# A change to a kernel

A Trainium2 kernel in raw Bass. Each change is traced through the code before it is run; then its result is given, and at the end why.

## The inputs

The reference program's inputs, by name, type and shape:

~~~text
x: float32 [8, 100, 512]
ctx_2048: float32 [8, 361, 512]
mask_BxSxS2_ff0: float32 [8, 100, 361]
L0_xattn_decay: float32 []
L0_xattn_W_in: float32 [512, 512]
L0_xattn_b_in: float32 [512]
L0_xattn_W_out: float32 [512, 512]
L0_xattn_b_out: float32 [512]
L0_xattn_gamma: float32 [512]
L0_xattn_beta: float32 [512]
L0_ffn_w1: float32 [2048, 512]
L0_ffn_w2: float32 [512, 2048]
L0_ffn_gamma: float32 [512]
L1_xattn_wq: float32 [512, 512]
L1_xattn_bq: float32 [512]
L1_xattn_wk: float32 [512, 512]
L1_xattn_bk: float32 [512]
L1_xattn_wv: float32 [512, 512]
L1_xattn_bv: float32 [512]
L1_xattn_wo: float32 [512, 512]
L1_xattn_bo: float32 [512]
L1_ffn_gate_w: float32 [8, 512]
L1_ffn_gate_b: float32 [8]
L1_ffn_bias: float32 [8]
L1_ffn_w1: float32 [8, 352, 512]
L1_ffn_b1: float32 [8, 352]
L1_ffn_w2: float32 [8, 512, 352]
L1_ffn_b2: float32 [8, 512]
~~~

## The kernel

This version passes the check below. Parts that the changes do not touch are left out, as marked.

~~~python
from contextlib import ExitStack
import concourse.bass as bass
from concourse import mybir
ALU = mybir.AluOpType
ACT = mybir.ActivationFunctionType
AX = mybir.AxisListType
F32 = mybir.dt.float32
F32R = mybir.dt.float32r
BF16 = mybir.dt.bfloat16
FP8 = mybir.dt.float8e4
I32 = mybir.dt.int32
B, S, D = 8, 100, 512
T = 361
P = 128
KC = D // P
NT = 3
TC = -(-T // NT)
# ... lines 18 to 24 stand in the diff
WP = D * FF // P // NW
E, EH = 8, 352
EC = 118
# ... lines 28 to 35 left out
def block_kernel(nc, x, ctxT, mask, decay, win, b_in, wout, b_out, gamma0, beta0, w1, w2, gammaf,
                 wq, bq, wk, bk, wv, bv, wo, bo, gate_w, gate_b, gate_bias, ew1, eb1, ew2, out):
    with ExitStack() as whole:
        def sb(stack, name, shape, dt=F32):
            return stack.enter_context(nc.sbuf_tensor(name, shape, dt))
        sems = {}
        def sem(name):
            if name not in sems:
# ... lines 44 to 52 stand in the diff
        slots_in = nc.dram_tensor("slots_in", [NBLK * P, ZW], F32, kind="Internal").ap()
        sums_out = nc.dram_tensor("sums_out", [B * S + P, D], F32, kind="Internal").ap()
        swo_dram = nc.dram_tensor("wo_scales", [D], F32, kind="Internal").ap()
        CT = sb(whole, "CT", [P, B, KC * TP])
        VS = sb(whole, "VS", [P, B * NT * VW])
        XR = sb(whole, "XR", [P, B, D])
        ident = sb(whole, "ident", [P, P])
        identb = sb(whole, "identb", [P, P], BF16)
        ones = sb(whole, "ones", [P, P])
        before = sb(whole, "before", [P, P])
        zeros = sb(whole, "zeros", [P, ZW // 2])
        cols = sb(whole, "cols", [P, 48])
        ps = whole.enter_context(nc.psum_tensor("ps", [P, 8, 512], F32))
        def vs(b):
            return VS[:, bass.ds(b * (NT * VW), NT * VW)]
# ... lines 68 to 93 left out
        cw, krow = h[:, 0:TP], h[:, TP:2 * TP]
        junk = [h[:, (2 + i) * TP:(2 + i) * TP + T] for i in range(3)]
        summ, boutB = xq[0:B, :], y[0:B, :]
        a.close()
        def stage(i):
            at = 2 * NT * VW + (i % NW) * WP
            return VS[:, at:at + WP]
        bb = ExitStack()
# ... lines 102 to 116 stand in the diff
        oQT = sb(bb, "oQT", [P, KC, S], BF16)
        g2 = sb(bb, "g2", [P, D])
        xq2b = sb(bb, "xq2b", [P, D], BF16)
        xq2T = oQT
        xbo = sb(bb, "xbo", [P, D])
        y2 = sb(bb, "y2", [P, D])
        sxB = sb(bb, "sxB", [P, S])
        t1 = sb(bb, "qt", [P, KC, S])
        swqB, bqB = sb(bb, "swqB", [P, KC, S]), sb(bb, "bqB", [P, KC, S])
        bvB, boB, swoB = sb(bb, "bvB", [P, D]), sb(bb, "boB", [P, D]), sb(bb, "swoB", [P, D])
        wqT = sb(bb, "wqT", [P, 2, KC, D], BF16)
        wsm = sb(bb, "wsm", [P, 4, 2, KC])
        bqS = sb(bb, "bqS", [P, KC])
        st6b, mvb = sb(bb, "st6b", [P, 6]), sb(bb, "mvb", [P, 2])
# ... lines 131 to 136 stand in the diff
        rsc = sb(cc, "rsc", [P, 2, B])
        gwT, gbB = sb(cc, "gwT", [P, KC, E]), sb(cc, "gbB", [P, 2, E])
        sc, sc2, cand = (sb(cc, n_, [P, B, E]) for n_ in ("sc", "sc2", "cand"))
        hot = sb(cc, "hot", [P, 3, B, E])
        best = sb(cc, "best", [P, 2, B])
        first_ = sb(cc, "first", [P, 2, B])
# ... lines 143 to 158 left out
        def batches(eng, body):
            body(0, 0, 0, True, False)
            with eng.Fori(0, B // 2 - 1) as it:
                body(it * 2 + 1, 1, it, False, False)
                body(it * 2 + 2, 0, it + 1, False, False)
            body(B - 1, 1, B // 2 - 1, False, True)
# ... lines 165 to 175 left out
        def block_expert(engine, s):
            return nc.values_load(blk_x[0:1, bass.ds(s, 1)], engines=[engine], min_val=0, max_val=E - 1,
                                  skip_runtime_bounds_check_because="it is a count held to E - 1 when made")
        def chain(eng, name, per):
            class Chain:
                def turn(self, t):
                    self.base, self.k = t * per, 0
                def __call__(self, ins, by_itself=False):
                    self.k += 1
                    ins.then_inc(sem(name), 1)
                    if by_itself:
                        alone(eng, (name, self.base + self.k))
                    else:
                        eng.wait_ge(sem(name), self.base + self.k)
# ... lines 190 to 208 stand in the diff
            eng.sem_inc(sem("gone_on"), 1)
        block = whole.enter_context(nc.Block())
        @block.sync
        def _(sp):
# ... lines 213 to 215 left out
            sp.dma_start(CT[:, 0, :], ctxT[0]).then_inc(sem("ctx_in0"), 16)
# ... lines 217 to 220 left out
            for b in range(1, B):
                sp.dma_start(CT[:, b, :], ctxT[b]).then_inc(sem(f"ctx_in{b}"), 16)
# ... lines 223 to 229 left out
            for t, src in ((gamma0B, gamma0), (beta0B, beta0), (gammafB, gammaf)):
                sp.dma_start(t[0:S, :], src.partition_broadcast(S)).then_inc(sem("vec_in"), 16)
# ... lines 232 to 235 left out
            for i in range(NBLK // 4):
                sp.dma_start(slots_in[i * 4 * P:(i + 1) * 4 * P].rearrange("(p r) (q c) -> p (r q) c", r=4, q=2),
                             zeros[:].unsqueeze(1).to_broadcast([P, 8, ZW // 2])).then_inc(sem("slots_zero"), 16)
# ... lines 239 to 241 left out
            with sp.Fori(0, B) as b:
                sp.wait_ge(sem("summ_used"), after(b))
                sp.dma_start(summB[0:S], summ_dram[b].partition_broadcast(S)).then_inc(sem("summ_in"), 16)
            sp.wait_ge(sem("a_done"), 4)
            sp.dma_start(wst[:, 0], wq).then_inc(sem("wqo_in"), 16)
            sp.dma_start(wst[:, 1], wo).then_inc(sem("wqo_in"), 16)
            sp.dma_start(bqS[:], bq).then_inc(sem("wqo_in"), 16)
            for t, src in ((bvB, bv), (boB, bo)):
                sp.dma_start(t[0:S, :], src.partition_broadcast(S)).then_inc(sem("bvo_in"), 16)
            sp.wait_ge(sem("wscale"), 1)
            sp.dma_start(swo_dram.rearrange("(j p) -> p j", p=P), wsm[:, 1, 1, :], allow_slow_non_contiguous=True)\
              .then_inc(sem("scratch_out"), 16)
            sp.wait_ge(sem("scratch_out"), 32)
            sp.dma_start(swoB[0:S, :], swo_dram.partition_broadcast(S)).then_inc(sem("bvo_in"), 16)
# ... lines 256 to 290 stand in the diff
            sp.dma_start(gwT[:], gate_w).then_inc(sem("c_in"), 16)
            sp.dma_start(gbB[0:S, 0, :], gate_b.partition_broadcast(S)).then_inc(sem("c_in"), 16)
            sp.dma_start(gbB[0:S, 1, :], gate_bias.partition_broadcast(S)).then_inc(sem("c_in"), 16)
# ... lines 294 to 308 left out
        def _(g):
            n = [0]
            def step(ins):
                n[0] += 1
                ins.then_inc(sem("pool_setup"), 1)
                g.wait_ge(sem("pool_setup"), n[0])
# ... lines 315 to 324 left out
            def rsqrt(dst, src, tmp, eps, tag, count, width=1):
                g.tensor_scalar(tmp, src, eps, None, ALU.add).then_inc(sem(tag + "_t"), 1)
# ... lines 327 to 332 left out
            def norms(b):
                g.wait_ge(sem("x1"), after(b))
                g.tensor_tensor(xb[0:S], XR[0:S, b, :], beta0B[0:S], ALU.add).then_inc(sem("xb"), 1)
                alone(g, ("mvA", b * 2 + 1))
                rsqrt(tk[0:S, 1:2], mv[0:S, 1:2], tk[0:S, 0:1], LN_EPS, "rsA", b * 3 + 1).then_inc(sem("rsA"), 1)
                alone(g, ("mvA", b * 2 + 2))
                rsqrt(tk[0:S, 3:4], mv[0:S, 1:2], tk[0:S, 2:3], LN_EPS, "rsA", b * 3 + 2).then_inc(sem("rsF"), 1)
                alone(g, ("rsF", b + 1))
                g.tensor_scalar(tk[0:S, 4:5], mv[0:S, 1:2], tk[0:S, 3:4], tk[0:S, 3:4], ALU.mult, ALU.mult)\
                 .then_inc(sem("msF"), 1)
                alone(g, ("msF", b + 1))
                rsqrt(tk[0:S, 6:7], tk[0:S, 4:5], tk[0:S, 5:6], RMS_EPS, "rsA", b * 3 + 3).then_inc(sem("rms"), 1)
                alone(g, ("rms", b + 1))
                g.tensor_tensor(tk[0:S, 7:8], tk[0:S, 3:4], tk[0:S, 6:7], ALU.mult).then_inc(sem("uscale"), 1)
            def body(b, last):
                alone(g, ("h_round", b + 1), ("t2", after(b * 2)))
                g.tensor_scalar(hq[0:S, FF // 2:], h[0:S, FF // 2:], -MAGIC, 1.0, ALU.add, ALU.mult)\
# ... lines 350 to 373 stand in the diff
            def with_bo(b):
                g.wait_ge(sem("x3"), after(b))
                g.tensor_tensor(xbo[0:S], XR[0:S, b, :], boB[0:S], ALU.add).then_inc(sem("xbo"), 1)
            def body(b, j, u, first, last):
                if not first:
# ... lines 379 to 386 stand in the diff
            with_bo(B - 1)
            g.wait_ge(sem("xbo"), B)
            g.tensor_copy(cols[:, 20:21], cols[:, 1:2]).then_inc(sem("b_done"), 1)
# ... lines 390 to 411 left out
            for t in range(NBLK):
# ... lines 413 to 416 left out
                g.indirect_dma_start(sums_out, bass.IndirectOffsetOnAxis(backI[:, t:t + 1], 0), yb[:, t % 2, :], None,
                                     bounds_check=B * S + P - 1, compute_op=ALU.add).then_inc(sem(f"y_out{t % 2}"), 16)
        @block.scalar
        def _(act):
# ... lines 421 to 424 left out
            act.copy(wkH[:].rearrange("p k n -> p (k n)"), stage(0)).then_inc(sem("wkvH"), 1)
            act.wait_ge(sem("stage_in1"), 16)
            act.copy(wvH[:].rearrange("p k n -> p (k n)"), stage(1)).then_inc(sem("wkvH"), 1)
            act.wait_ge(sem("consts"), 1)
            def high_context(b):
                act.copy(cxH[:].rearrange("p k t -> p (k t)"), CT[:, b, :]).then_inc(sem("cxH"), 1)
            for w in range(2):
# ... lines 432 to 443 left out
                for c in range(NW):
                    act.activation(stage(2 + c), stage(2 + c), ACT.Identity, bias=cols[:, C_MAGIC:C_MAGIC + 1],
                                   scale=wsc[:, w, 2:3]).then_inc(sem("w_round"), 1)
            def body(b, last):
                for m in range(KC):
                    if m == KC - 1:
                        act.wait_ge(sem("t1"), after(b + 1))
                        act.copy(xqT[:].rearrange("p k s -> p (k s)"), ps[:, 6, 0:KC * S // 2].bitcast(BF16))\
                           .then_inc(sem("xqT"), 1)
                    alone(act, ("k_mm", b * KC + m + 1))
                    act.activation(CT[:, b, m * TP:(m + 1) * TP], ps[:, m % 2, 0:TP], ACT.Identity,
                                   bias=biases[:, 1, m:m + 1]).then_inc(sem("k_copied"), 1)
                act.wait_ge(sem("dq1"), b + 1)
                act.wait_ge(sem("hq0"), after(b))
                act.wait_ge(sem("hq1"), after(b))
                for m in range(4):
                    act.wait_ge(sem("g1"), after(b * 4 + m + 1))
                    act.activation(h[0:S, m * 512:(m + 1) * 512], ps[0:S, 2 + m, :], ACT.Gelu,
                                   scale=tk[0:S, 12:13]).then_inc(sem("gelu"), 1)
                for half in range(2):
                    act.wait_ge(sem("t2"), after(b * 2 + 1 + half))
                    act.copy(hqT[:, half * 8:half * 8 + 8, :].rearrange("p k s -> p (k s)"),
                             ps[:, 6 + half, 0:4 * S].bitcast(BF16)).then_inc(sem("hqT0"), 1)
                if not last:
                    alone(act, ("v_mm", after((b + 1) * NT)))
                    high_context(b + 1)
            passes(act, body)
            act.wait_ge(sem("hqT0"), after(2 * B))
            act.copy(cols[:, 21:22], cols[:, 0:1]).then_inc(sem("a_done"), 1)
            act.wait_ge(sem("a_done"), 4)
            act.wait_ge(sem("wscale"), 2)
            for w in range(2):
                for j in range(KC):
                    act.activation(wst[:, w, j, :], wst[:, w, j, :], ACT.Identity, bias=cols[:, C_MAGIC:C_MAGIC + 1],
                                   scale=wsm[:, 2, w, j:j + 1]).then_inc(sem("wq_round"), 1)
# ... lines 479 to 488 stand in the diff
                   .then_inc(sem("xq2T"), 1)
            def turned_o(b):
# ... lines 491 to 522 stand in the diff
            act.wait_ge(sem("b_done"), 4)
            for b in range(B):
                act.wait_ge(sem("z_t"), b + 1)
                act.copy(zT[:, b % 2].rearrange("p k s -> p (k s)"), ps[:, b % 2, 0:KC * S]).then_inc(sem("zT"), 1)
            act.wait_ge(sem("gap"), 1)
            act.activation(gate[0:S, 1], gate[0:S, 0], ACT.Exp).then_inc(sem("gap_exp"), 1)
            def step(s, j, u):
                if started(s):
                    act.wait_ge(sem("h_turned"), s)
                    act.copy(hTe[0:EC, 1 - j].rearrange("p c s -> p (c s)"), ps[0:EC, 5 - j, 0:3 * P])\
                       .then_inc(sem("hT"), 1)
                if within(s, 0):
                    act.wait_ge(sem("h_biased"), s + 1)
                    act.activation(hs[:, j, 0:EH], hb[:, j], ACT.Silu).then_inc(sem("h_act"), 1)
                if started(s):
                    act.wait_ge(sem("y_mm"), s)
                    if s > 2:
                        act.wait_ge(sem(f"y_out{1 - j}"), 16 * ((s - 1) // 2))
                    act.wait_ge(sem("x_taken"), s)
                    act.activation(yb[:, 1 - j], ps[:, 7 - j, :], ACT.Copy, scale=share[:, s - 1:s])\
                       .then_inc(sem("y_copied"), 1)
            act.wait_ge(sem("c_setup"), 8)
            blocks(step)
        @block.tensor
# ... lines 547 to 552 stand in the diff
                pe.matmul(ps[:, 5, w * NW:(w + 1) * NW], ones[:, :], asum[:, w, :], start=True, stop=True)\
                  .then_inc(sem("pe_once"), 1)
            pe.wait_ge(sem("kvw"), KC * B)
# ... lines 556 to 569 left out
            def keys(b, m):
                if m < 2:
                    pe.wait_ge(sem("v_copied"), after(b * NT))
# ... lines 573 to 581 left out
            def values(b, c):
                if c < 2:
                    pe.wait_ge(sem("k_copied"), after(b * KC + c + 3))
                else:
                    pe.wait_ge(sem("v_copied"), after(b * NT + 1))
                n = 0
                for cx, wt in ((cxH, wvH), (cxH, wvL), (cxL, wvH)):
                    for k in range(KC):
                        mm = pe.matmul(ps[0:TC, c % 2, :], cx[:, k, c * TC:(c + 1) * TC], wt[:, k, :],
                                       start=(n == 0), stop=(n == 3 * KC - 1))
                        n += 1
                mm.then_inc(sem("v_mm"), 1)
            def body(b, last):
# ... lines 595 to 602 left out
                mm.then_inc(sem("t1"), 1)
# ... lines 604 to 614 left out
                pe.wait_ge(sem("x2"), after(b))
                for half in range(2):
# ... lines 617 to 619 left out
                    mm.then_inc(sem("t2"), 1)
# ... lines 621 to 627 left out
            pe.wait_ge(sem("x2"), after(B))
            pe.matmul(ps[:, 0, 0:1], ones[:, :], ones[:, 0:1], start=True, stop=True).then_inc(sem("a_done"), 1)
            pe.wait_ge(sem("a_done"), 4)
            for i in range(8):
                w, k = divmod(i, KC)
# ... lines 633 to 639 left out
            def turn_rows(src, name, b):
                for k in range(KC):
                    mm = pe.transpose(ps[:, 7, k * S // 2:(k + 1) * S // 2].bitcast(BF16), src[0:S, k * P:(k + 1) * P],
                                      identb[0:S, 0:S])
# ... lines 644 to 714 stand in the diff
            pe.wait_ge(sem("x3"), after(B))
            pe.matmul(ps[:, 0, 0:1], ones[:, :], ones[:, 0:1], start=True, stop=True).then_inc(sem("b_done"), 1)
            pe.wait_ge(sem("b_done"), 4)
            pe.wait_ge(sem("experts_in"), 32 * E)
            pe.wait_ge(sem("c_in"), 64)
            for b in range(B + 1):
                if b < B:
                    pe.wait_ge(sem("z"), b + 1)
                    for k in range(KC):
                        mm = pe.transpose(ps[:, b % 2, k * S:(k + 1) * S], z[0:S, b, k * P:(k + 1) * P],
                                          ident[0:S, 0:S])
# ... lines 726 to 746 left out
            def step(s, j, u):
                if within(s, 0):
                    e = block_expert(mybir.EngineType.PE, s)
                    pe.wait_ge(sem("xT"), s + 1)
                    for k in range(KC):
                        mm = pe.matmul(ps[:, 2 + j, 0:EH], xT[:, j, k, :], CT[:, e, k * EH:(k + 1) * EH],
                                       start=(k == 0), stop=(k == KC - 1))
                    mm.then_inc(sem("h_mm"), 1)
                if started(s):
                    pe.wait_ge(sem("h_act"), s)
                    for c in range(3):
                        mm = pe.transpose(ps[0:EC, 5 - j, c * P:(c + 1) * P], hs[:, 1 - j, c * EC:(c + 1) * EC], ident[:, :])
                    mm.then_inc(sem("h_turned"), 1)
                if within(s, 1):
                    turn_x(s + 1, 1 - j, u + j)
                if started(s):
                    e = block_expert(mybir.EngineType.PE, s - 1)
                    pe.wait_ge(sem("hT"), s)
                    for c in range(3):
                        mm = pe.matmul(ps[:, 7 - j, :], hTe[0:EC, 1 - j, c, :], vs(e)[0:EC, c * D:(c + 1) * D],
                                       start=(c == 0), stop=(c == 2))
                    mm.then_inc(sem("y_mm"), 1)
# ... lines 769 to 772 left out
        def _(dve):
# ... lines 774 to 791 left out
            for b in range(B):
                dve.wait_ge(sem(f"ctx_in{b}"), 16)
                for k in range(KC):
# ... lines 795 to 797 left out
                    dve.tensor_tensor_reduce(out=junk[i % 3], in0=CT[:, b, k * TP:k * TP + T], in1=cw[:, 0:T],
                                             scale=1.0, scalar=0.0, op0=ALU.mult, op1=ALU.add,
                                             accum_out=kvw[:, k, b:b + 1]).then_inc(sem("kvw"), 1)
            def w_scale(w):
# ... lines 802 to 804 left out
                dve.reciprocal(wsc[:, w, 2:3], wsc[:, w, 1:2]).then_inc(sem("w_scale"), 1)
            def ternary(w):
                dst = (w1q, w2q)[w]
# ... lines 808 to 813 left out
            dve.tensor_tensor(xm[:], ps[:, 7, 0:KC * B].rearrange("p (k b) -> p k b", k=KC),
                              biases[:, 2, :].unsqueeze(2).to_broadcast([P, KC, B]), ALU.add).then_inc(sem("xm"), 1)
# ... lines 816 to 823 left out
            dve.tensor_tensor(summ, ps[0:B, 6, :], boutB, ALU.add).then_inc(sem("summ_ready"), 1)
# ... lines 825 to 835 left out
            def rows(b):
# ... lines 837 to 839 left out
                dve.scalar_tensor_tensor(out=y[0:S], in0=xr, scalar=rs0[0:S, bass.ds(b, 1)], in1=summB[0:S],
                                         op0=ALU.mult, op1=ALU.add).then_inc(sem("summ_used"), 1)
                dve.wait_ge(sem("summ_used"), after(b + 1))
# ... lines 843 to 849 left out
                dve.scalar_tensor_tensor(out=xr, in0=xq[0:S], scalar=tk[0:S, 1:2], in1=xb[0:S],
                                         op0=ALU.mult, op1=ALU.add).then_inc(sem("x1"), 1)
            def ffn_rows(b):
# ... lines 853 to 867 left out
                dve.wait_ge(sem("t1"), after(b))
                dve.tensor_scalar(xqb[0:S], xq[0:S], MAGIC, None, ALU.subtract).then_inc(sem("xqb"), 1)
                chr_.end()
            def body(b, last):
# ... lines 872 to 883 left out
                ch(dve.reciprocal(tk[0:S, 20:21], tk[0:S, 19:20]))
                ch(dve.tensor_scalar(tk[0:S, 21:22], tk[0:S, 20:21], QMAX, None, ALU.mult))
                dve.tensor_scalar(h[0:S, FF // 2:], h[0:S, FF // 2:], tk[0:S, 21:22], MAGIC, ALU.mult, ALU.add)\
                   .then_inc(sem("h_round"), 1)
                ch(dve.tensor_scalar(h[0:S, 0:FF // 2], h[0:S, 0:FF // 2], tk[0:S, 21:22], MAGIC, ALU.mult, ALU.add))
                dve.wait_ge(sem("t2"), after(b * 2))
                dve.tensor_scalar(hq[0:S, 0:FF // 2], h[0:S, 0:FF // 2], MAGIC, None, ALU.subtract)\
                   .then_inc(sem("hq0"), 1)
                for c in range(NT):
# ... lines 893 to 901 stand in the diff
                if not last:
                    ffn_rows(b + 1)
                dve.wait_ge(sem("g2"), after(b + 1))
                dve.scalar_tensor_tensor(out=xr, in0=ps[0:S, 7, :], scalar=tk[0:S, 22:23], in1=xr,
                                         op0=ALU.mult, op1=ALU.add).then_inc(sem("x2"), 1)
# ... lines 907 to 909 left out
            passes(dve, body)
            dve.wait_ge(sem("x2"), after(B))
            dve.tensor_copy(cols[:, 22:23], cols[:, 0:1]).then_inc(sem("a_done"), 1)
            dve.wait_ge(sem("a_done"), 4)
            ch = once
            dve.wait_ge(sem("wqo_in"), 48)
# ... lines 916 to 922 left out
            dve.reciprocal(wsm[:, 2], wsm[:, 1]).then_inc(sem("wscale"), 1)
            dve.wait_ge(sem("wqo_in"), 48)
            inv = float(HD) ** -0.5
            for m in range(KC):
                dve.tensor_scalar(swqB[:, m, :], ones[:, 0:S], wsm[:, 1, 0, m:m + 1], inv, ALU.mult, ALU.mult)
                ch(dve.tensor_scalar(bqB[:, m, :], ones[:, 0:S], bqS[:, m:m + 1], inv, ALU.mult, ALU.mult))
            for i in range(8):
                dve.wait_ge(sem("wq_round"), i + 1)
                dve.tensor_scalar(wstb[:, i // KC, i % KC, :], wst[:, i // KC, i % KC, :], MAGIC, None, ALU.subtract)\
                   .then_inc(sem("wq_b"), 1)
            for i in range(1, 8, 2):
# ... lines 934 to 1021 stand in the diff
            dve.wait_ge(sem("c_in"), 64)
            dve.wait_ge(sem("c_setup"), 8)
# ... lines 1024 to 1028 left out
            for b in range(B):
                dve.tensor_scalar(z[0:S, b, 0:D], XR[0:S, b, :], mvc[0:S, b, 0:1], rsc[0:S, 1, b:b + 1],
                                  ALU.subtract, ALU.mult).then_inc(sem("z"), 1)
            dve.wait_ge(sem("logit"), B)
            def over_b(v):
                return v.unsqueeze(1).to_broadcast([S, B, E])
# ... lines 1035 to 1050 left out
            dve.tensor_tensor(hot[0:S, 2], hot[0:S, 0], hot[0:S, 1], ALU.add).then_inc(sem("hot"), 1)
            dve.tensor_tensor(gate[0:S, 0], best[0:S, 1], best[0:S, 0], ALU.subtract).then_inc(sem("gap"), 1)
# ... lines 1053 to 1058 left out
            dve.tensor_tensor(z[0:S, :, D:D + E], cand[0:S], pick[0:S], ALU.add).then_inc(sem("shares"), 1)
# ... lines 1060 to 1087 left out
            def step(s, j, u):
                if within(s, 0):
                    e = block_expert(mybir.EngineType.DVE, s)
                    take_x(s, j, e)
                    alone(dve, ("h_mm", s + 1))
                    dve.tensor_tensor(hb[:, j], ps[:, 2 + j, 0:EH], b1B[:, e, :], ALU.add).then_inc(sem("h_biased"), 1)
                if within(s, 1):
                    copy_x(s + 1, 1 - j)
# ... lines 1096 to 1149 left out
~~~

## The check

Each version is built for the chip and then run in the instruction-level simulator with its race detector on. The run must end, and the outputs must be finite and agree with the reference within bounds. A version can fail by a data race, a semaphore race, a deadlock, NaN or inf, wrong values, a read of memory that it has not written, or a refusal by the build. The simulator fills memory that was never written with NaN and refuses most reads of bytes that still belong to an earlier tile.

## Change 1, to the kernel above

~~~diff
--- before.py
+++ after.py
@@ -18,7 +18,7 @@
 TP = 364
 HEADS, HD = 16, 32
 HPC = P // HD
-VW = HEADS * (HD + 1)
+VW = HEADS * HD
 FF = 2048
 FC = FF // P
 NW = 4
@@ -44,9 +44,9 @@
                 sems[name] = whole.enter_context(nc.semaphore(name))
             return sems[name]
         credited = ("g1", "g2", "gelu", "hq0", "hq1", "hqT0", "k_copied", "oQT", "oQb",
-                    "o_norm", "summ_used", "t1", "t2", "v_copied", "v_mm", "x1", "x2", "x3",
-                    *(f"{name}{r}" for name in ("exp", "masked", "p_copied", "p_turned", "pv", "score")
-                      for r in range(2)))
+                    "o_norm", "o_back", "oT_out", "summ_used", "t1", "t2", "v_copied", "v_mm", "x1", "x2", "x3",
+                    *(f"{name}{r}" for name in ("p_copied", "p_turned") for r in range(2)),
+                    *(f"{name}{r}" for name in ("exp", "masked", "score") for r in range(HPC)))
         def after(count):
             return count + 1
         summ_dram = nc.dram_tensor("summary_rows", [B, D], F32, kind="Internal").ap()
@@ -102,15 +102,12 @@
         staging = ExitStack()
         wst = sb(staging, "wst", [P, 2, KC, D])
         wstb = sb(staging, "wstb", [P, 2, KC, D], BF16)
-        staging.close()
-        KH = sb(bb, "KH", [P, KC, TP], F32R)
-        qH, qL = sb(bb, "qH", [P, KC, S], F32R), sb(bb, "qL", [P, KC, S], F32R)
-        K3 = sb(bb, "K3", [3 * HD, HEADS, TP], F32R)
-        q3 = sb(bb, "q3", [3 * HD, HEADS, S], F32R)
+        qn = sb(bb, "qn", [P, 2, KC, S])
         maskS = sb(bb, "maskS", [P, 2, T + 1])
-        sN = sb(bb, "sN", [P, 2, TP])
-        pE = sb(bb, "pE", [P, 2, NT * TC + 1])
-        pT = sb(bb, "pT", [P, 2, NT, S])
+        sN = sb(bb, "sN", [P, HPC, TP])
+        pE = sb(bb, "pE", [P, HPC, NT * TC + 1])
+        pT = sb(bb, "pT", [P, 2 * KC, NT, S])
+        sums, oTs = sb(bb, "sums", [P, 2, HEADS]), sb(bb, "oTs", [P, KC, S])
         nmx = sb(bb, "nmx", [P, HEADS])
         oN = sb(bb, "oN", [P, D])
         oQb = sb(bb, "oQb", [P, D], BF16)
@@ -131,6 +128,7 @@
         tb = sb(bb, "tb", [P, 24])
         rinv = sb(bb, "rinv", [P, HEADS])
         bb.close()
+        staging.close()
         cc = ExitStack()
         z, zT = sb(cc, "z", [P, B, ZW]), sb(cc, "zT", [P, 2, KC, S])
         st6c, mvc = sb(cc, "st6c", [P, B, 6]), sb(cc, "mvc", [P, B, 2])
@@ -190,19 +188,16 @@
                 def end(self):
                     assert self.k == per, (name, self.k)
             return Chain()
-        def head(i):
-            return i % KC, i // KC, i % KC * HPC + i // KC
-        TURN, MIX = 2, 3
+        TURN = 2
+        def groups_mixed(groups):
+            return groups + 2
         def behind(b, i, first):
             if i >= 0:
                 return b, i
             return None if first else (b - 1, i + HEADS)
-        def turn_done(eng, name, b, r):
-            for q in range(2):
-                eng.wait_ge(sem(f"{name}{q}"), after(b * 8 + 2 * r + 2))
-        def stacked(eng, b):
+        def read_by_heads(eng, b):
             for r in range(HPC):
-                eng.wait_ge(sem(f"kq_in{r}"), (b + 1) * 96)
+                eng.wait_ge(sem(f"score{r}"), after((b + 1) * KC))
         def alone(eng, *waits):
             for name, v in waits:
                 eng.wait_ge(sem(name), v)
@@ -256,35 +251,16 @@
             for j in range(2):
                 sp.dma_start(maskS[0:S, j, 0:T], mask[j]).then_inc(sem(f"mask_in{j}"), 16)
             def expert_loads(b, j, more):
-                stacked(sp, b)
+                read_by_heads(sp, b)
                 sp.dma_start(CT[:, b, 0:KC * EH], ew1[b]).then_inc(sem("experts_in"), 16)
-                sp.wait_ge(sem("o_norm"), after(b + 1))
+                sp.wait_ge(sem("mixed"), groups_mixed((b + 1) * KC))
                 sp.dma_start(vs(b)[0:EC, 0:3 * D], ew2[b]).then_inc(sem("experts_in"), 16)
                 if more:
                     sp.wait_ge(sem("mask_used"), b + 1)
                     sp.dma_start(maskS[0:S, j, 0:T], mask[b + 2]).then_inc(sem(f"mask_in{j}"), 16)
-            def stack(dst, parts, r):
-                for i, src in enumerate(parts):
-                    sp.dma_start(dst[i * HD:(i + 1) * HD, r::HPC, :].bitcast(F32), src[r * HD:(r + 1) * HD].bitcast(F32))\
-                      .then_inc(sem(f"kq_in{r}"), 16)
-            def stack_batch(b, first):
-                low = CT[:, b, :].bitcast(F32R).rearrange("p (k t) -> p k t", k=KC)
-                sp.wait_ge(sem("kL"), b + 1)
-                for r in range(HPC):
-                    if r == HPC - 1:
-                        sp.wait_ge(sem("q_ready"), b + 1)
-                        for q in range(HPC - 1):
-                            stack(q3, (qH, qL, qH), q)
-                    if not first:
-                        turn_done(sp, "score", b - 1, r)
-                    stack(K3, (KH, KH, low), r)
-                stack(q3, (qH, qL, qH), HPC - 1)
-            stack_batch(0, True)
-            stack_batch(1, False)
             with sp.Fori(0, B // 2 - 1) as it:
                 for j in range(2):
                     expert_loads(it * 2 + j, j, True)
-                    stack_batch(it * 2 + j + 2, False)
             expert_loads(B - 2, 0, False)
             expert_loads(B - 1, 1, False)
             sp.wait_ge(sem("b_done"), 4)
@@ -350,24 +326,14 @@
                  .then_inc(sem("hq1"), 1)
                 if not last:
                     norms(b + 1)
-                g.wait_ge(sem("v_copied"), after((b + 1) * NT))
-                g.tensor_copy(vs(b)[0:TC, :].rearrange("p (c h w) -> p c h w", c=NT, h=HEADS)[:, :, :, HD],
-                              ones[0:TC, 0:NT * HEADS].rearrange("p (c h) -> p c h", c=NT))\
-                 .then_inc(sem("v_ones"), 1)
             g.wait_ge(sem("vec_in"), 64)
             norms(0)
             passes(g, body)
             g.wait_ge(sem("hq1"), after(B))
-            g.wait_ge(sem("v_ones"), B)
             g.tensor_copy(cols[:, 20:21], cols[:, 0:1]).then_inc(sem("a_done"), 1)
             g.wait_ge(sem("a_done"), 4)
-            for i in range(2):
+            for i in range(HPC):
                 g.memset(pE[0:S, i, T:NT * TC + 1], 0.0).then_inc(sem("pool_setup"), 1)
-            def low_keys(b):
-                g.wait_ge(sem("kH"), b + 1)
-                g.tensor_tensor(CT[:, b, :].bitcast(F32R), CT[:, b, :],
-                                KH[:].rearrange("p k t -> p (k t)").bitcast(F32), ALU.subtract)\
-                 .then_inc(sem("kL"), 1)
             def rstd_b(b):
                 alone(g, ("mvB", b + 1))
                 rsqrt(tb[0:S, 1:2], mvb[0:S, 1:2], tb[0:S, 0:1], LN_EPS, "rsB_t", b + 1).then_inc(sem("rsB"), 1)
@@ -379,8 +345,6 @@
                     with_bo(b - 1)
                 if not last:
                     rstd_b(b + 1)
-                    low_keys(b + 1)
-            low_keys(0)
             rstd_b(0)
             g.wait_ge(sem("bvo_in"), 48)
             batches(g, body)
@@ -479,10 +443,6 @@
             for i in range(0, 8, 2):
                 act.wait_ge(sem("wq_t"), i + 1)
                 act.copy(wqT[:, i // KC, i % KC, :], ps[:, i, 0:D // 2].bitcast(BF16)).then_inc(sem("wqT_act"), 1)
-            def high_keys(b, first):
-                if not first:
-                    stacked(act, b - 1)
-                act.copy(KH[:].rearrange("p k t -> p (k t)"), CT[:, b, :]).then_inc(sem("kH"), 1)
             def turned_x(b):
                 act.wait_ge(sem("xq2_t"), b + 1)
                 act.copy(xq2T[:].rearrange("p k s -> p (k s)"), ps[:, 7, 0:KC * S // 2].bitcast(BF16))\
@@ -491,32 +451,39 @@
                 act.wait_ge(sem("oq_t"), b + 1)
                 act.copy(oQT[:].rearrange("p k s -> p (k s)"), ps[:, 7, 0:KC * S // 2].bitcast(BF16))\
                    .then_inc(sem("oQT"), 1)
+            def copy_turned(bt, ht):
+                r, n = ht % 2, bt * 8 + ht // 2
+                act.wait_ge(sem(f"p_turned{r}"), after(n + 1))
+                act.wait_ge(sem("mixed"), groups_mixed(bt * KC + ht // HPC - 1))
+                act.copy(pT[0:TC, ht % (2 * HPC)].rearrange("p c s -> p (c s)"), ps[0:TC, 4 + r, 0:NT * S])\
+                   .then_inc(sem(f"p_copied{r}"), 1)
             def body(b, j, u, first, last):
-                for h_ in range(HEADS + (TURN if last else 0)):
-                    if h_ < HEADS:
-                        r, n = h_ % 2, b * 8 + h_ // 2
-                        act.wait_ge(sem(f"masked{r}"), after(n + 1))
-                        act.wait_ge(sem(f"p_turned{r}"), after(n))
-                        act.activation(pE[0:S, r, 0:T], sN[0:S, r, 0:T], ACT.Exp, scale=-1.0,
-                                       bias=nmx[0:S, h_:h_ + 1]).then_inc(sem(f"exp{r}"), 1)
+                for h_ in range(HEADS):
+                    g, q = h_ // HPC, h_ % HPC
+                    act.wait_ge(sem(f"masked{q}"), after(b * KC + g + 1))
+                    if not (first and g == 0):
+                        act.wait_ge(sem(f"p_turned{h_ % 2}"), after(b * 8 + h_ // 2 - 1))
+                    act.activation(pE[0:S, q, 0:T], sN[0:S, q, 0:T], ACT.Exp, scale=-1.0, bias=nmx[0:S, h_:h_ + 1],
+                                   accum_out=sums[0:S, j, h_:h_ + 1]).then_inc(sem(f"exp{q}"), 1)
                     at_turn = behind(b, h_ - TURN, first)
                     if at_turn:
-                        bt, ht = at_turn
-                        r, n = ht % 2, bt * 8 + ht // 2
-                        act.wait_ge(sem(f"p_turned{r}"), after(n + 1))
-                        act.wait_ge(sem(f"pv{r}"), after(n))
-                        act.copy(pT[0:TC, r].rearrange("p c s -> p (c s)"), ps[0:TC, 2 + r, 0:NT * S])\
-                           .then_inc(sem(f"p_copied{r}"), 1)
-                    if h_ == 5 and not last:
-                        high_keys(b + 1, False)
-                    if h_ == 6 and not last:
+                        copy_turned(*at_turn)
+                    if h_ == 1 and not last:
                         turned_x(b + 1)
-                    if h_ == 10 and not first:
+                    if h_ == 3 and not first:
+                        rows_out(b - 1)
+                    if h_ == 11 and not first:
                         turned_o(b - 1)
+            def rows_out(b):
+                act.wait_ge(sem("mixed"), groups_mixed((b + 1) * KC))
+                act.wait_ge(sem("o_back"), after(b))
+                act.copy(oTs[:].rearrange("p k s -> p (k s)"), ps[:, 6, 0:KC * S]).then_inc(sem("oT_out"), 1)
             act.wait_ge(sem("wq_t"), 8)
-            high_keys(0, True)
             turned_x(0)
             batches(act, body)
+            for ht in range(HEADS - TURN, HEADS):
+                copy_turned(B - 1, ht)
+            rows_out(B - 1)
             turned_o(B - 1)
             act.wait_ge(sem("oQT"), after(B))
             act.copy(cols[:, 21:22], cols[:, 1:2]).then_inc(sem("b_done"), 1)
@@ -547,6 +514,7 @@
         def _(pe):
             for name in credited:
                 pe.sem_inc(sem(name), 1)
+            pe.sem_inc(sem("mixed"), 2)
             pe.wait_ge(sem("consts"), 1)
             def weight_total(w):
                 pe.wait_ge(sem("abs_sum"), NW * (w + 1))
@@ -644,71 +612,85 @@
                 mm.then_inc(sem(name), 1)
             def queries(b):
                 pe.wait_ge(sem("xq2T"), b + 1)
-                pe.transpose(ps[:, 6, KC * S:(KC + 1) * S], tb[0:S, 4:5].to_broadcast([S, P]), ident[0:S, 0:S])
+                pe.transpose(ps[:, 7, KC * S:(KC + 1) * S], tb[0:S, 4:5].to_broadcast([S, P]), ident[0:S, 0:S])
                 for m in range(KC):
                     for k in range(KC):
-                        mm = pe.matmul(ps[:, 6, m * S:(m + 1) * S], wqT[:, 0, k, m * P:(m + 1) * P], xq2T[:, k, :],
+                        mm = pe.matmul(ps[:, 7, m * S:(m + 1) * S], wqT[:, 0, k, m * P:(m + 1) * P], xq2T[:, k, :],
                                        start=(k == 0), stop=(k == KC - 1))
                 mm.then_inc(sem("q_mm"), 1)
             def out_rows(b):
                 pe.wait_ge(sem("oQT"), after(b + 1))
                 for k in range(KC):
-                    mm = pe.matmul(ps[0:S, 6, :], oQT[:, k, :], wqT[:, 1, k, :], start=(k == 0), stop=(k == KC - 1))
+                    mm = pe.matmul(ps[0:S, 7, :], oQT[:, k, :], wqT[:, 1, k, :], start=(k == 0), stop=(k == KC - 1))
                 mm.then_inc(sem("wo_mm"), 1)
-            def body(b, j, u, first, last):
-                for h_ in range(HEADS + (MIX if last else 0)):
-                    if h_ < HEADS:
-                        r, n, hd = h_ % 2, b * 8 + h_ // 2, head(h_)[2]
-                        if h_ % KC == 0:
-                            pe.wait_ge(sem(f"kq_in{h_ // KC}"), (b + 1) * 96)
-                        pe.wait_ge(sem(f"masked{r}"), after(n))
-                        pe.matmul(ps[0:S, r, 0:TP], q3[:, hd, :], K3[:, hd, :], start=True, stop=True)\
-                          .then_inc(sem(f"score{r}"), 1)
-                    at_turn = behind(b, h_ - TURN, first)
-                    if at_turn and at_turn[1] < HEADS:
-                        bt, ht = at_turn
-                        r, n = ht % 2, bt * 8 + ht // 2
-                        pe.wait_ge(sem(f"exp{r}"), after(n + 1))
-                        pe.wait_ge(sem(f"p_copied{r}"), after(n))
-                        for c in range(NT):
-                            mm = pe.transpose(ps[0:TC, 2 + r, c * S:(c + 1) * S], pE[0:S, r, c * TC:(c + 1) * TC],
-                                              ident[0:S, 0:S])
-                        mm.then_inc(sem(f"p_turned{r}"), 1)
-                    at_mix = behind(b, h_ - MIX, first)
-                    if at_mix:
-                        bm, hh = at_mix
-                        r, n, hd = hh % 2, bm * 8 + hh // 2, head(hh)[2]
-                        pe.wait_ge(sem(f"p_copied{r}"), after(n + 1))
-                        if hh == 0:
-                            pe.wait_ge(sem("o_norm"), after(bm))
-                        for c in range(NT):
-                            at = c * VW + hd * (HD + 1)
-                            mm = pe.matmul(ps[0:S, 4 + hd // 8, hd % 8 * (HD + 1):(hd % 8 + 1) * (HD + 1)],
-                                           pT[0:TC, r, c, :], vs(bm)[0:TC, at:at + HD + 1],
-                                           start=(c == 0), stop=(c == NT - 1))
-                        mm.then_inc(sem(f"pv{r}"), 1)
-                    if h_ == 5 and not last:
+            def scores(b, g):
+                if g == 0:
+                    pe.wait_ge(sem("q_ready"), b + 1)
+                for r in range(HPC):
+                    pe.wait_ge(sem(f"masked{r}"), after(b * KC + g))
+                for r in range(HPC):
+                    at = slice(r * HD, (r + 1) * HD)
+                    pe.matmul(ps[0:S, r, 0:T], qn[at, b % 2, g, :], CT[at, b, g * TP:g * TP + T], start=True, stop=True)\
+                      .then_inc(sem(f"score{r}"), 1)
+            def turn_head(b, h_):
+                r, n = h_ % 2, b * 8 + h_ // 2
+                pe.wait_ge(sem(f"exp{h_ % HPC}"), after(b * KC + h_ // HPC + 1))
+                pe.wait_ge(sem(f"p_copied{r}"), after(n))
+                for c in range(NT):
+                    mm = pe.transpose(ps[0:TC, 4 + r, c * S:(c + 1) * S], pE[0:S, h_ % HPC, c * TC:(c + 1) * TC],
+                                      ident[0:S, 0:S])
+                mm.then_inc(sem(f"p_turned{r}"), 1)
+            def mix_group(b, g):
+                for r in range(2):
+                    pe.wait_ge(sem(f"p_copied{r}"), after(b * 8 + 2 * g + 2))
+                if g == 0:
+                    pe.wait_ge(sem("oT_out"), after(b))
+                for c in range(NT):
+                    for r in range(HPC):
+                        at = c * VW + (g * HPC + r) * HD
+                        mm = pe.matmul(ps[r * HD:(r + 1) * HD, 6, g * S:(g + 1) * S], vs(b)[0:TC, at:at + HD],
+                                       pT[0:TC, (g * HPC + r) % (2 * HPC), c, :], start=(c == 0), stop=(c == NT - 1))
+                mm.then_inc(sem("mixed"), 1)
+            def rows_back(b):
+                pe.wait_ge(sem("oT_out"), after(b + 1))
+                if b < B - 2:
+                    pe.wait_ge(sem("q_ready"), b + 3)
+                pe.wait_ge(sem("x3"), after(b))
+                for k in range(KC):
+                    mm = pe.transpose(ps[0:S, 7, k * P:(k + 1) * P], oTs[:, k, :], ident[:, :])
+                mm.then_inc(sem("o_back"), 1)
+            def body(b):
+                for h_ in range(HEADS):
+                    g = h_ // HPC
+                    if h_ % HPC == 0:
+                        if g < KC - 1:
+                            scores(b, g + 1)
+                        elif b < B - 1:
+                            scores(b + 1, 0)
+                    turn_head(b, h_)
+                    if h_ % HPC == 1 and b * KC + g:
+                        mix_group(*divmod(b * KC + g - 1, KC))
+                    if h_ == 0 and b < B - 1:
                         pe.wait_ge(sem("xq2b"), b + 2)
-                        if not first:
-                            pe.wait_ge(sem("oQT"), after(b - 1))
+                        pe.wait_ge(sem("x3"), after(b - 1))
                         turn_rows(xq2b, "xq2_t", b + 1)
-                    if h_ == 7 and not last:
-                        if not first:
-                            pe.wait_ge(sem("x3"), after(b - 1))
+                    if h_ == 2 and b < B - 1:
                         queries(b + 1)
-                    if h_ == 9 and not first:
-                        if not last:
-                            pe.wait_ge(sem("xq2T"), b + 2)
+                    if h_ == 4 and b:
+                        rows_back(b - 1)
+                    if h_ == 9 and b:
                         pe.wait_ge(sem("oQb"), after(b))
                         turn_rows(oQb, "oq_t", b - 1)
-                    if h_ == 11 and not first:
-                        if not last:
-                            pe.wait_ge(sem("q_ready"), b + 2)
+                    if h_ == 11 and b:
                         out_rows(b - 1)
             pe.wait_ge(sem("xq2b"), 1)
             turn_rows(xq2b, "xq2_t", 0)
             queries(0)
-            batches(pe, body)
+            scores(0, 0)
+            for b in range(B):
+                body(b)
+            mix_group(B - 1, KC - 1)
+            rows_back(B - 1)
             pe.wait_ge(sem("oQb"), after(B))
             turn_rows(oQb, "oq_t", B - 1)
             out_rows(B - 1)
@@ -893,9 +875,7 @@
                     if c == NT - 1 and not last:
                         rows(b + 1)
                     dve.wait_ge(sem("v_mm"), after(b * NT + c + 1))
-                    dve.tensor_copy(vs(b)[0:TC, c * VW:(c + 1) * VW].rearrange("p (h w) -> p h w", h=HEADS)[:, :, 0:HD],
-                                    ps[0:TC, c % 2, :].rearrange("p (h w) -> p h w", h=HEADS))\
-                       .then_inc(sem("v_copied"), 1)
+                    dve.tensor_copy(vs(b)[0:TC, c * VW:(c + 1) * VW], ps[0:TC, c % 2, :]).then_inc(sem("v_copied"), 1)
                 if not last:
                     low_context(b + 1)
                 ch(dve.tensor_scalar(tk[0:S, 22:23], tk[0:S, 19:20], wsc[0:S, 1, 1:2], 1.0 / QMAX, ALU.mult, ALU.mult))
@@ -934,88 +914,74 @@
                 dve.wait_ge(sem("wq_t"), i + 1)
                 dve.tensor_copy(wqT[:, i // KC, i % KC, :], ps[:, i, 0:D // 2].bitcast(BF16)).then_inc(sem("wqT_dve"), 1)
             dve.wait_ge(sem("bvo_in"), 48)
-            chp, chf = chain(dve, "dve_prep", 11), chain(dve, "dve_finish", 7)
+            chp, chf = chain(dve, "dve_prep", 9), chain(dve, "dve_finish", 7)
             def row_scale(ch, rows, am, scale, inv_):
                 ch(dve.tensor_reduce(am, rows, AX.X, ALU.max, apply_absolute_value=True))
                 ch(dve.tensor_scalar(scale, am, 1.0 / QMAX, 1e-8, ALU.mult, ALU.max))
                 ch(dve.reciprocal(inv_, scale))
-            def prep_stats(b):
+            def prep_stats(b, j):
                 chp.turn(b)
                 chp(dve.bn_stats(st6b[0:S], XR[0:S, b, :]), True)
                 dve.bn_aggr(mvb[0:S], st6b[0:S]).then_inc(sem("mvB"), 1)
-            def prep_norm(b):
+            def prep_norm(b, j):
                 dve.wait_ge(sem("rsB"), b + 1)
                 chp(dve.tensor_scalar(g2[0:S], XR[0:S, b, :], mvb[0:S, 0:1], tb[0:S, 1:2], ALU.subtract, ALU.mult))
-            def prep_scale(b):
+            def prep_scale(b, j):
                 row_scale(chp, g2[0:S], tb[0:S, 3:4], tb[0:S, 4:5], tb[0:S, 5:6])
-            def prep_round(b):
+            def prep_round(b, j):
                 chp(dve.tensor_scalar(g2[0:S], g2[0:S], tb[0:S, 5:6], MAGIC, ALU.mult, ALU.add))
                 dve.tensor_scalar(xq2b[0:S], g2[0:S], MAGIC, None, ALU.subtract).then_inc(sem("xq2b"), 1)
-            def prep_rescale(b):
+            def prep_rescale(b, j):
                 dve.wait_ge(sem("q_mm"), b + 1)
-                chp(dve.tensor_copy(sxB[:], ps[:, 6, KC * S:(KC + 1) * S]))
-                chp(dve.tensor_tensor(t1[:], ps[:, 6, 0:KC * S].rearrange("p (k s) -> p k s", k=KC),
+                chp(dve.tensor_copy(sxB[:], ps[:, 7, KC * S:(KC + 1) * S]))
+                chp(dve.tensor_tensor(t1[:], ps[:, 7, 0:KC * S].rearrange("p (k s) -> p k s", k=KC),
                                       sxB[:].unsqueeze(1).to_broadcast([P, KC, S]), ALU.mult))
-            def prep_bias(b):
+            def prep_bias(b, j):
                 chp(dve.tensor_tensor(t1[:], t1[:], swqB[:], ALU.mult))
-                chp(dve.tensor_tensor(t1[:], t1[:], bqB[:], ALU.add))
-            def prep_split(b, first):
-                if not first:
-                    stacked(dve, b - 1)
-                chp(dve.tensor_copy(qH[:], t1[:]))
-                dve.tensor_tensor(qL[:], t1[:], qH[:].bitcast(F32), ALU.subtract).then_inc(sem("q_ready"), 1)
+                dve.tensor_tensor(qn[:, j], t1[:], bqB[:], ALU.add).then_inc(sem("q_ready"), 1)
                 chp.end()
-            def finish1(b):
+            def finish1(b, j):
                 chf.turn(b)
-                for r in range(2):
-                    dve.wait_ge(sem(f"pv{r}"), after((b + 1) * 8))
-                o = ps[0:S, 4:6, 0:8 * (HD + 1)].rearrange("p g (h w) -> p g h w", h=8)
-                chf(dve.reciprocal(rinv[0:S].rearrange("p (g h) -> p g h", g=2), o[:, :, :, HD]))
-                dve.tensor_tensor(oN[0:S].rearrange("p (g h w) -> p g h w", g=2, h=8), o[:, :, :, 0:HD],
-                                  rinv[0:S].rearrange("p (g h) -> p g h", g=2).unsqueeze(3)
-                                  .to_broadcast([S, 2, 8, HD]), ALU.mult).then_inc(sem("o_norm"), 1)
-            def finish2(b):
+                dve.wait_ge(sem("o_back"), after(b + 1))
+                chf(dve.reciprocal(rinv[0:S], sums[0:S, j]))
+                dve.tensor_tensor(oN[0:S].rearrange("p (h w) -> p h w", h=HEADS),
+                                  ps[0:S, 7, :].rearrange("p (h w) -> p h w", h=HEADS),
+                                  rinv[0:S].unsqueeze(2).to_broadcast([S, HEADS, HD]), ALU.mult).then_inc(sem("o_norm"), 1)
+            def finish2(b, j):
                 dve.wait_ge(sem("o_norm"), after(b + 1))
                 chf(dve.tensor_tensor(oN[0:S], oN[0:S], bvB[0:S], ALU.add))
-            def finish3(b):
+            def finish3(b, j):
                 row_scale(chf, oN[0:S], tb[0:S, 6:7], tb[0:S, 7:8], tb[0:S, 8:9])
-            def finish4(b):
+            def finish4(b, j):
                 chf(dve.tensor_scalar(oN[0:S], oN[0:S], tb[0:S, 8:9], MAGIC, ALU.mult, ALU.add))
                 dve.tensor_scalar(oQb[0:S], oN[0:S], MAGIC, None, ALU.subtract).then_inc(sem("oQb"), 1)
-            def finish5(b):
+            def finish5(b, j):
                 dve.wait_ge(sem("wo_mm"), b + 1)
-                chf(dve.scalar_tensor_tensor(out=y2[0:S], in0=ps[0:S, 6, :], scalar=tb[0:S, 7:8], in1=swoB[0:S],
+                chf(dve.scalar_tensor_tensor(out=y2[0:S], in0=ps[0:S, 7, :], scalar=tb[0:S, 7:8], in1=swoB[0:S],
                                              op0=ALU.mult, op1=ALU.mult))
                 chf.end()
                 dve.wait_ge(sem("xbo"), b + 1)
                 dve.tensor_tensor(XR[0:S, b, :], y2[0:S], xbo[0:S], ALU.add).then_inc(sem("x3"), 1)
             def body(b, j, u, first, last):
                 dve.wait_ge(sem(f"mask_in{j}"), 16 * u + 16)
-                for h_ in range(HEADS + 1):
-                    if h_ < HEADS:
-                        r, n = h_ % 2, b * 8 + h_ // 2
-                        alone(dve, (f"score{r}", after(n + 1)), (f"exp{r}", after(n)))
-                        dve.tensor_tensor_reduce(out=sN[0:S, r, 0:T], in0=ps[0:S, r, 0:T], in1=maskS[0:S, j, 0:T],
-                                                 scale=-1.0, scalar=3.4e38, op0=ALU.add, op1=ALU.min,
-                                                 accum_out=nmx[0:S, h_:h_ + 1]).then_inc(sem(f"masked{r}"), 1)
+                for h_ in range(HEADS):
+                    q, n = h_ % HPC, b * KC + h_ // HPC
+                    alone(dve, (f"score{q}", after(n + 1)), (f"exp{q}", after(n)))
+                    dve.tensor_tensor_reduce(out=sN[0:S, q, 0:T], in0=ps[0:S, q, 0:T], in1=maskS[0:S, j, 0:T],
+                                             scale=-1.0, scalar=3.4e38, op0=ALU.add, op1=ALU.min,
+                                             accum_out=nmx[0:S, h_:h_ + 1]).then_inc(sem(f"masked{q}"), 1)
                     if not first and h_ in finish_at:
-                        finish_at[h_](b - 1)
+                        finish_at[h_](b - 1, 1 - j)
                     if not last and h_ in prep_at:
-                        prep_at[h_](b + 1)
+                        prep_at[h_](b + 1, 1 - j)
                 dve.tensor_copy(cols[:, 24:25], cols[:, 0:1]).then_inc(sem("mask_used"), 1)
-            finish_at = {2: finish1, 5: finish2, 6: finish3, 7: finish4, 13: finish5}
-            prep_at = {0: prep_stats, 2: prep_norm, 3: prep_scale, 4: prep_round,
-                       8: prep_rescale, 9: prep_bias, 10: lambda b: prep_split(b, False)}
-            prep_stats(0)
-            prep_norm(0)
-            prep_scale(0)
-            prep_round(0)
-            prep_rescale(0)
-            prep_bias(0)
-            prep_split(0, True)
+            finish_at = {9: finish1, 10: finish2, 11: finish3, 12: finish4, 15: finish5}
+            prep_at = {0: prep_stats, 1: prep_norm, 2: prep_scale, 3: prep_round, 6: prep_rescale, 7: prep_bias}
+            for step in prep_at.values():
+                step(0, 0)
             batches(dve, body)
             for step in finish_at.values():
-                step(B - 1)
+                step(B - 1, (B - 1) % 2)
             dve.wait_ge(sem("x3"), after(B))
             dve.tensor_copy(cols[:, 22:23], cols[:, 1:2]).then_inc(sem("b_done"), 1)
             dve.wait_ge(sem("b_done"), 4)
~~~

### Trace

1. Hunks in order.
- `VW` 528→512: `VS`, `vs(b)`, `stage(i)`.
- `credited`: adds `o_back`, `oT_out`, four-way `exp/masked/score`; drops `pv`.
- Buffers: `KH,qH,qL,K3,q3` go; `qn,sums,oTs` come; `sN,pE` get 4 slots, `pT` 8; `staging` closes later.
- Helpers: `groups_mixed`, `read_by_heads`.
- SP: stacking DMAs go; expert loads wait on `score{r}` and `mixed`.
- Pool: `v_ones`, `low_keys` go; four `pE` memsets.
- Act: `copy_turned`, `rows_out`, `accum_out=sums`.
- PE: `mixed` credit 2; scores banks 0–3, turns 4–5, mix 6, the rest bank 7.
- DVE: contiguous V copy; prep/finish reschedule, chain 11→9.

2. Sizes. `vs(b)` is 3*512 = 1536 floats; `vs(b)[0:EC, 0:3 * D]` is exactly 1536. `stage` ends at 3072+4*2048 = 11264 ≤ 12288. `pE` is 364 wide and memset covers 361..363; turns read 0..362.

3. Space, bytes per partition. Printed whole-kernel tensors: CT 46592, VS 49152, XR 16384, the small ones about 3 KB, near 115 KB. `staging` 24576. New `bb` near 60048. That is about 199.8 KB of the about 208 KiB the Trainium skill leaves after DMA scratch. The old stack was about 197.5 KB, so the growth is about 2.3 KB with 13 KB spare. `bb.close()` precedes `staging.close()`, which is stack order. Moving `staging` under `bb` only removes an overlap.

4. Head layout. `scores(b, g)` uses rows r*32 of chunk g, head g*4+r. `mix_group` reads V at `(g * HPC + r) * HD` and writes partitions r*32, columns g*100 of bank 6. `rows_back` transposes chunk k to columns k*128, so features come back in natural order for `bvB` and wo. Does the old `head()` permutation survive anywhere printed? Act and DVE now use `h_` for `nmx` and `sums`, and PE uses the same index. Closed.

5. Operand legality. Scores have K=32 from partitions 0/32/64/96, both operands F32 and on the same rows, output 361 floats in bank r. The Trainium skill's TensorE page gives 0/32/64/96 as tile starts, and its PSUM page forbids different row tiles sharing a bank; the four go to four banks. Mix uses four column tiles in bank 6 on disjoint quadrants, which is allowed. Does interleaving c outside r break accumulation? A `start` at c=0 clears only its own quadrant of bank 6, so the others keep their bits; earlier groups' columns are already complete and keep data. Closed. One increment on the last matmul covers the group, since matmuls complete in order.

6. Score banks. `scores(b, g)` waits `masked{r}` ≥ after(4b+g). For (0,0) that is 1, the credit. For (0,1) it is 2: DVE heads 0..3 done. For (1,0) it is 5: all of batch 0 masked. DVE waits `score{q}` after(n+1) and `exp{q}` after(n), so `sN` slot q is free. `qn[:, 1-j]` for b+1 was last read by scores of b-1, which DVE has already waited for.

7. `pE`/`pT`. Act head 4 of batch 0 waits `p_turned0` ≥ after(1): head 0 turned, the previous owner of slot 0. Heads 0–3 of batch 1 need after(7), after(8): heads 12–15 of batch 0. `copy_turned` into slot ht%8 with G=4bt+ht//4 waits `mixed` ≥ G+1, and the credit is 2, so G-1 groups are done; the former owner is group G-2. For G=0 the threshold 1 is met. Bank 4+r is reused after `p_copied{r}` ≥ after(n). Closed.

8. Bank 7 in body(b), middle b=3. h0: `x3` ≥ 3, batches 0 and 1 finished, then the xq2 turn for 4. h2: `xq2T` ≥ 5, queries(4). h4: `rows_back(2)` waits `oT_out` ≥ 4, `q_ready` ≥ 5 (DVE has read queries(4)) and `x3` ≥ 3. h9: `oQb` ≥ 4, after `finish1(2)` read the bank. h11: `oQT` ≥ 4, then `out_rows(2)`; finish5 reads before `x3`. The shared `xq2T = oQT`: `turned_o` waits `oq_t`, issued after queries whose result DVE has consumed. Tail: `rows_back(7)` skips `q_ready` because 7 is not below 6; queries(7) were consumed before scores(7,0). Closed.

9. Bank 6 and `oTs`. `mix_group(b,0)` waits `oT_out` ≥ after(b), so the prior batch was copied. `rows_out(b)` waits `mixed` ≥ 4(b+1)+2 and `o_back` ≥ after(b). Both ordered.

10. Deadlock, batch 3. PE h0 waits `xq2b` 5, from DVE h3. DVE 0–3 need scores(3,0), issued in body 2 at h12, plus Pool `rsB`; Pool's `with_bo(2)` needs `x3` ≥ 3, which finish5(1) gave in DVE body 2. PE h1 mix(2,3) needs `p_copied` of heads 14 and 15, Act steps 0 and 1. PE h2 needs Act `turned_x` at step 1. Act step 3 `rows_out(2)` needs mix(2,3), issued at PE h1. PE h4 needs DVE 4–7; DVE h6 needs `q_mm` from PE h2; DVE h7 gives `q_ready`. PE h8 needs DVE 8–11; finish1 at 9 needs `o_back` from PE h4. PE h9 needs `oQb` from DVE h12, which needs scores(3,3) from PE h8 and exp of head 8; Act step 8 needs only head 6 turned. Act step 11 `turned_o` needs PE h9, and PE h11's `p_copied1` comes earlier in that step. PE h12 needs masked 12–15, whose `exp` waits end at head 11. No cycle.
The tail has Act copying heads 14 and 15, PE mixing group 31, `rows_out(7)`, `rows_back(7)` and the finishes, in a matching order.

11. Chains: prep 1+1+3+1+2+1 = 9; finish 1+1+3+1+1 = 7. `chp.end()` matches.

12. `sums[:, j]`: Act writes parity b%2, and finish1(b-1, 1-j) reads the matching one after `o_back`, which follows every exp through turn, copy and mix. Reuse in body b+1 waits `masked` issued after the reciprocal that `chf` waited for. The padded zeros lie outside 0:T, so the sum covers 361 columns.

13. Expert loads: CT[b] is overwritten after `score{r}` ≥ 4(b+1)+1 for all four r, its only remaining readers; VS[b] after four groups mixed. Pool's extra memsets add to `pool_setup`, whose later waits, if any, are left out. Their bytes precede Pool's `rsB`, on which `xq2b` and every turn depend.

14. Weighing. No fault follows from the printed lines. The riskiest new access is bank 7, shared by five producers; `q_ready` ≥ b+3 in `rows_back` and the `x3` waits close it. Residual risk sits in tile rules at partition 96 and in left-out lines. The forecast is a pass.

Verdict before the run: it passes the check (chance of passing: 77 in 100).

### Result

The version passed the check. It also gave the right result on a Trainium2 chip.

## Why change 1 passed

A near version failed with a data race:

~~~text
RaceCondition: Single-core race (core 0)
WRITE(wst) without proper synchronization with prior op WRITE(pE) which is Pool instruction #98, but this WRITE is only synchronized with Pool instructions through #97. The current op is SDMA packets on HWDGE queue of SP (qSPDynamicHW) engines 0,1,2,3,4,5,6,7,8,9,10,11,12,13,14,15 (#43 on engine 0).
Prior Instruction I-400 :  PL Memset wait:S[a_done]>=4 out=[dt.float32@pE_set+361:[[1456, 100], [1, 3]]] mode=Const constant=0  update:S[pool_setup]++1
[cut]
~~~

From that version to this one:

~~~diff
--- before.py
+++ after.py
@@ -103,5 +103,4 @@
         wst = sb(staging, "wst", [P, 2, KC, D])
         wstb = sb(staging, "wstb", [P, 2, KC, D], BF16)
-        staging.close()
         qn = sb(bb, "qn", [P, 2, KC, S])
         maskS = sb(bb, "maskS", [P, 2, T + 1])
@@ -130,4 +129,5 @@
         rinv = sb(bb, "rinv", [P, HEADS])
         bb.close()
+        staging.close()
         cc = ExitStack()
         z, zT = sb(cc, "z", [P, B, ZW]), sb(cc, "zT", [P, 2, KC, S])
~~~

The easiest break is the memory under `pE`. SP loads `wst` after `sp.wait_ge(sem("a_done"), 4)`, and Pool zeroes the padding of `pE` behind the same wait. Nothing printed orders one after the other, so their bytes must not overlap.

The moved `staging.close()` ensures that: it stands after `bb.close()`, so the `bb` tensors lie above `wst` and `wstb`.

In the near version it stood before `qn`, so `bb` reused those 24,576 bytes. There `qn` (3,200), `maskS` (2,896) and `sN` (5,824) put `pE` at about 11,900 to 17,800, across the end of `wst` at 16,384. The message names this pair: the Memset on `pE_set+361`, waiting `S[a_done]>=4`, against the DMA write of `wst`, synchronized only through Pool #97.

The kernel before the change also closed `staging` early. There `KH`, `qH`, `qL` and `K3` filled the first 32,320 bytes, so `pE`, at about 44,500, was clear of the staging bytes. Removing them took that cover away.

By the code, the near version's `maskS` load would also land on `wst` with no printed wait for its rounding (not run).

The rule comes from the code and the message: a shared start barrier does not order two writers after it.

The trace in hindsight. The forecast was right. Step 3 decided it, though thinly: "only removes an overlap" is true, but it names neither the `pE` memset nor the `wst` load that the overlap would set racing. Recounted: `bb` is 60,048 bytes, `CT` 46,592, `VS` 49,152, the chains 9 and 7, and the batch 3 waits 3, 4 and 5.

The space total in step 3 leaves out any unprinted tensors and estimates `zeros`, whose `ZW` is not printed, and step 13 leans on `rsqrt` lines that are partly left out. The pass settles that the build found space and accepted the tiles at partition 96. The chip result settles the latter there too.

To carry over. When a change drops or resizes tensors in a stack that reuses a closed stack's bytes, recompute the offsets and check that every early writer on top is ordered with the old bytes' users; waiting on the same barrier does not order them.
